# A change to a kernel

A Trainium2 kernel in raw Bass. Each change is traced through the code before it is run; then its result is given, and at the end why.

## The inputs

The reference program's inputs, by name, type and shape:

~~~text
x: float32 [8, 56, 256]
ctx_512: float32 [8, 1500, 64]
L0_xattn_Wq: float32 [2048, 256]
L0_xattn_w_kc_q: float32 [16, 128, 192]
L0_xattn_w_kc_kv: float32 [16, 128, 64]
L0_xattn_W_qr: float32 [16, 192, 64]
L0_xattn_W_kr: float32 [16, 64, 64]
L0_xattn_Wo: float32 [256, 2048]
L0_ffn_W1: float32 [7, 256, 256]
L0_ffn_Wg: float32 [7, 256, 256]
L0_ffn_W2: float32 [7, 256, 256]
L0_ffn_Ws1: float32 [256, 256]
L0_ffn_Wsg: float32 [256, 256]
L0_ffn_Ws2: float32 [256, 256]
L0_ffn_gate_w: float32 [256, 7]
L0_ffn_gate_b: float32 [7]
L0_ffn_biases: float32 [7]
~~~

## The kernel

This version passes the check below. Parts that the changes do not touch are left out, as marked.

~~~python
from contextlib import ExitStack
import numpy as np
import concourse.bass as bass
from concourse import mybir
F32 = mybir.dt.float32
F16 = mybir.dt.float16
ALU = mybir.AluOpType
ACT = mybir.ActivationFunctionType
X_AXIS = mybir.AxisListType.X
BATCH, SEQ, DM = 8, 56, 256
KEYS, DC = 1500, 64
HEADS, DK, DCQ, RANK = 16, 128, 192, 64
PAIRS = HEADS // 2
TOK = BATCH * SEQ
HALF = PAIRS * SEQ
ROWS = 2 * HALF
KP, KT_N = 125, 12
STEPS = 2 * KT_N
RT = ROWS // 128
MXQ = 3
MXC = KEYS // MXQ
WARM_UP = 9
CHUNKS = RT * MXQ
RING = 12
TT, TP = 4, 112
EXPERTS, ROUTED, TOP_K, HID = 8, 7, 3, 256
LN_EPS = 1e-5
KT_AFTER = 2
TAIL_AFTER = 3
QS = 16.0
WS, HS = 64.0, 16.0
EW = 3 * 2 * HID
W_PARTS = 3
FIRST_ORDER = [0, 4, 1, 5, 2, 6, 3]
POOL_TILES = [0, 1, 2, 4, 6, 8, 10]
DVE_TILES = [t for t in range(KT_N) if t not in POOL_TILES]
POOL_ADDS, DVE_ADDS = 2 * (len(POOL_TILES) - 1), 2 * (len(DVE_TILES) - 1)
def max_chunks_at(k):
    return [c for c in range(CHUNKS) if 3 + c * 17 // CHUNKS == k]
def high_at(c):
    return (7, 9, 12) if c < 7 else (6, 8, 10)
def low_at(c):
    return (9, 21, 23) if c < 7 else (9, 12, 14)
def adds_after(tiles, t, j):
    i = max(tiles.index(t), 1)
    return 2 * (i - 1) + j + 1
def build(nc, x, ctx, wqr, wkr, kcq, wq, kckv, wo, w_exp, gate_w, gate_b, biases, before, cos, sin, out):
    es = ExitStack()
    with es:
        def sb(name, shape, dt=F32):
            return es.enter_context(nc.sbuf_tensor(name, shape, dt))
        def sem(name):
            return es.enter_context(nc.semaphore(name))
        Q_hi = sb("Q_hi", [128, BATCH * ROWS], F16)
        Q_lo = sb("Q_lo", [128, BATCH * ROWS], F16)
        K_both = [sb(f"K_both{i}", [128, KT_N, KP], F16) for i in range(2)]
        K_hi1 = [sb(f"K_hi1{i}", [128, KT_N, KP], F16) for i in range(2)]
        V = [sb(f"V{i}", [KP, KT_N, DC]) for i in range(2)]
        roped = sb("roped", [KP, KT_N, DC])
        rot = sb("rot", [KP, KT_N, DC])
        K_split = sb("K_split", [KP, KT_N, 2 * DC], F16)
        kv = sb("kv", [128, BATCH, KT_N * DC])
        cs = sb("cs", [KP, 2, KT_N * DC])
        W = sb("W", [128, 12288])
        Wq = W[:, 0:4096].rearrange("p (h d) -> p h d", h=HEADS)
# ... lines 66 to 71 left out
        G = sb("G", [128, 11776])
# ... lines 73 to 82 left out
        xn1 = G[0:TP, 9728:10752].rearrange("p (i d) -> p i d", i=TT)
        Pr = G[0:KP, 0:RING * HALF].rearrange("p (s n) -> p s n", s=RING)
        o = RING * HALF
        acc_dve = [G[0:KP, o + i * ROWS:o + (i + 1) * ROWS].rearrange("p (j n) -> p j n", j=2) for i in range(2)]
        o += 2 * ROWS
        acc_pool = [G[0:KP, o + i * ROWS:o + (i + 1) * ROWS].rearrange("p (j n) -> p j n", j=2) for i in range(2)]
        ctx_raw = sb("ctx_raw", [128, HALF])
        sums = sb("sums", [128, HALF])
        sums_thin = sb("sums_thin", [128, 7])
        recip_thin = sb("recip_thin", [128, 7])
        recip_row = sb("recip_row", [2, HALF])
        recip = sb("recip", [128, HALF])
        ctxT = sb("ctxT", [128, PAIRS, TP])
        VF = sb("VF", [128, PAIRS, DM])
# ... lines 97 to 103 left out
        mx = sb("mx", [128, RT])
        mx16 = sb("mx16", [128, RT], F16)
        ident = sb("ident", [128, 128])
        ident16 = sb("ident16", [128, 128], F16)
# ... lines 108 to 125 left out
        banks = [es.enter_context(nc.psum_tensor(f"bank{i}", [128, 512], F32)) for i in range(8)]
        MX, ST, PV, AUX = banks[0:2], banks[2:5], banks[5], banks[6:8]
        VF_BANKS = [banks[i] for i in (4, 5, 2, 3)]
# ... lines 129 to 134 left out
        fold_made, fold_act, fold_dve, q_made, q0_hi_ready, q0_lo_ready, q_copied, q_staged, q_lo_staged, q1_spread, q_spread, vf_made, vf_ready = (
            sem(n) for n in ("fold_made", "fold_act", "fold_dve", "q_made", "q0_hi_ready", "q0_lo_ready", "q_copied", "q_staged",
                             "q_lo_staged", "q1_spread", "q_spread", "vf_made", "vf_ready"))
        rope_ready, k_hi_ready, k_lo_ready, kt_made, kt_ready, k_hi1_copied, v_copied = (
            sem(n) for n in ("rope_ready", "k_hi_ready", "k_lo_ready", "kt_made", "kt_ready", "k_hi1_copied", "v_copied"))
        mx_made, mx_read, mx_whole, mx16_ready, m_made, m_ready = (
            sem(n) for n in ("mx_made", "mx_read", "mx_whole", "mx16_ready", "m_made", "m_ready"))
        st_made, exp_done, pv_done, ctx_saved, dve_added, pool_added = (
            sem(n) for n in ("st_made", "exp_done", "pv_done", "ctx_saved", "dve_added", "pool_added"))
        sum_merged, w_hi_ready, w_lo_ready, sum_made, sum_saved, sum_thin, recip_done, recip_rowed, recip_wide, ctx_ready, proj_made, x1_ready = (
            sem(n) for n in ("sum_merged", "w_hi_ready", "w_lo_ready", "sum_made", "sum_saved", "sum_thin", "recip_done", "recip_rowed", "recip_wide",
# ... lines 146 to 150 left out
        def batches(eng, body):
            body(0, 0)
            with eng.Fori(0, 2) as n:
                body(n, 1)
                body(n, 2)
            for b in (5, 6, 7):
                body(0, b)
        def first(n, c):
            return c == 0
        def has_next(n, c):
            return c < 7
        def has_rope(n, c):
            return c < 6
        @block.sync
        def _(sp):
            sp.dma_start(Wqr, wqr).then_inc(in_fold1, 16)
            sp.wait_ge(clear_ready, 1)
            for j in range(2):
                sp.dma_start(Wkr[64 * j:64 * j + 64, :, 64 * j:64 * j + 64], wkr[64 * j:64 * j + 64]).then_inc(in_fold1, 16)
            sp.dma_start(Kcq, kcq).then_inc(in_fold2, 16)
            sp.dma_start(x_sb[:], x.rearrange("(i p) d -> p i d", p=TP)).then_inc(in_x, 16)
            sp.dma_start(Wq, wq.rearrange("(h k) d -> k h d", k=DK)).then_inc(in_wq, 16)
            sp.dma_start(kv[0:KP, 0, :], ctx[0].rearrange("(p t) c -> p (t c)", p=KP)).then_inc(in_kv0, 16)
            sp.dma_start(cs[:, 0, :], cos).then_inc(in_cs, 16)
            sp.dma_start(cs[:, 1, :], sin).then_inc(in_cs, 16)
            sp.dma_start(kv[0:KP, 1, :], ctx[1].rearrange("(p t) c -> p (t c)", p=KP)).then_inc(in_kv1, 16)
            sp.dma_start(Kckv, kckv).then_inc(in_vfold, 16)
            sp.dma_start(WoT, wo).then_inc(in_vfold, 16)
            for b in range(2, BATCH):
                sp.dma_start(kv[0:KP, b, :], ctx[b].rearrange("(p t) c -> p (t c)", p=KP)).then_inc(in_kvs, 16)
            sp.dma_start(gw[:], gate_w).then_inc(in_gate, 16)
            sp.dma_start(gb[:], gate_b).then_inc(in_gate, 16)
            sp.dma_start(bi[:], biases).then_inc(in_gate, 16)
            sp.dma_start(bef[:], before).then_inc(in_gate, 16)
            def copy_v(n, c):
                b = 2 * n + c
                sp.wait_ge(rope_ready, b + 1)
                if c >= 2:
                    sp.wait_ge(pv_done, KT_N * (b - 1))
                sp.dma_start(V[c % 2][:], roped[:]).then_inc(v_copied, 16)
            def copy_k(n, c):
                b = 2 * n + c
                sp.wait_ge(kt_ready, 2 * (b + 1))
                sp.dma_start(K_hi1[c % 2][0:64], K_both[c % 2][0:64]).then_inc(k_hi1_copied, 16)
            def load_expert(n, c):
                b = 2 * n + c
                if c >= 1:
                    sp.wait_ge(w_lo_ready, W_PARTS * b)
                sp.dma_start(raw_w, w_exp[bass.ds(b, 1)].rearrange("e p n -> (e p) n")).then_inc(in_experts, 16)
            copy_v(0, 0)
            copy_k(0, 0)
            Qh, Ql = (q[:, ROWS:].rearrange("p (b j n) -> p b j n", b=BATCH - 1, j=2) for q in (Q_hi, Q_lo))
            Sh, Sl = (q[:, HALF:].rearrange("p (b n) -> p b n", b=BATCH - 1) for q in (stage_hi, stage_lo))
            sp.wait_ge(q_staged, PAIRS)
            for of, spread in ((slice(0, 1), q1_spread), (slice(1, BATCH - 1), q_spread)):
                for j in range(2):
                    for to in range(2):
                        sp.dma_start(Qh[64 * to:64 * to + 64, of, j], Sh[64 * j:64 * j + 64, of]).then_inc(spread, 16)
            sp.wait_ge(q_lo_staged, PAIRS)
            for j in range(2):
                sp.dma_start(Ql[0:64, :, j], Sl[64 * j:64 * j + 64]).then_inc(q_spread, 16)
            sp.wait_ge(q1_spread, 4 * 16)
            sp.wait_ge(q_spread, 6 * 16)
            sp.wait_ge(vf_ready, PAIRS)
            def normaliser(n, c):
                b = 2 * n + c
                sp.wait_ge(sum_saved, b + 1)
                for j in range(2):
                    sp.dma_start(sums_thin[64 * j:64 * j + 64, :], sums[64 * j:64 * j + 1, :]).then_inc(sum_thin, 16)
                sp.wait_ge(recip_done, b + 1)
                for j in range(2):
                    sp.dma_start(recip_row[j:j + 1, :], recip_thin[64 * j:64 * j + 64, :]).then_inc(recip_rowed, 16)
                sp.wait_ge(recip_rowed, 32 * (b + 1))
                for j in range(2):
                    sp.dma_start(recip[64 * j:64 * j + 64, :],
                                 recip_row[j:j + 1, :].unsqueeze(1).to_broadcast([1, 64, HALF])).then_inc(recip_wide, 16)
            def body(n, c):
                if has_next(n, c):
                    copy_v(n, c + 1)
                load_expert(n, c)
                if has_next(n, c):
                    copy_k(n, c + 1)
                if not first(n, c):
                    normaliser(n, c - 1)
            batches(sp, body)
# ... lines 236 to 241 left out
        def _(pool):
# ... lines 243 to 252 left out
            for i in range(2):
                nc.gpsimd.memset(K_hi1[i][64:128], 0.0)
            nc.gpsimd.memset(Q_lo[64:128, :].bitcast(F32), 0.0).then_inc(clear_ready, 1)
            pool.wait_ge(clear_ready, 2)
            for i in range(2):
# ... lines 258 to 260 left out
            def rope(n, c):
                b = 2 * n + c
                raw = kvf[0:KP, bass.ds(b * (KT_N * DC), KT_N * DC)].rearrange("p (t c) -> p t c", c=DC)
                cosv, sinv = (cs[:, i, :].rearrange("p (t c) -> p t c", c=DC) for i in range(2))
                pool.wait_ge(v_copied, 16 * b)
                pool.wait_ge(k_lo_ready, b)
                nc.gpsimd.tensor_tensor(roped[:], raw, cosv, ALU.mult)
                h = DC // 2
                nc.gpsimd.tensor_tensor(rot[:, :, 0:h], raw[:, :, h:DC], sinv[:, :, 0:h], ALU.mult)
                nc.gpsimd.tensor_tensor(rot[:, :, h:DC], raw[:, :, 0:h], sinv[:, :, h:DC], ALU.mult).then_inc(pool_seq, 1)
                pool.wait_ge(pool_seq, 1 + b)
                nc.gpsimd.tensor_tensor(roped[:], roped[:], rot[:], ALU.add).then_inc(rope_ready, 1)
            def low(n, c):
                b = 2 * n + c
                pool.wait_ge(k_hi_ready, b + 1)
                nc.gpsimd.tensor_tensor(K_split[:, :, DC:2 * DC], roped[:], K_split[:, :, 0:DC], ALU.subtract)\
                    .then_inc(k_lo_ready, 1)
            def add(n, c, i, j):
                b = 2 * n + c
                t = POOL_TILES[i]
                pool.wait_ge(exp_done, STEPS * b + 2 * t + j + 1)
                to = acc_pool[c % 2][:, j, :]
                if i == 1:
                    a = Pr[:, (2 * POOL_TILES[0] + j) % RING, :]
                else:
                    a = to
                    pool.wait_ge(pool_added, POOL_ADDS * b + 2 * (i - 1) + j - 1)
                nc.gpsimd.tensor_tensor(to, a, Pr[:, (2 * t + j) % RING, :], ALU.add).then_inc(pool_added, 1)
# ... lines 289 to 291 left out
            for p in range(PAIRS):
                pool.wait_ge(q_staged, p + 1)
                part = slice(SEQ * p, SEQ * p + SEQ)
                hi, lo, q = (v.rearrange("q (b n) -> q b n", b=BATCH)[:, 1:, part] for v in (stage_hi, stage_lo, stage_q))
                nc.gpsimd.tensor_tensor(lo, q, hi, ALU.subtract).then_inc(q_lo_staged, 1)
            low(0, 1)
            pool.wait_ge(in_kvs, 16 * (BATCH - 2))
            def body(n, c):
                for j in range(2):
                    add(n, c, 1, j)
                if has_rope(n, c):
                    rope(n, c + 2)
                for i in range(2, len(POOL_TILES)):
                    if i == len(POOL_TILES) - 1 and has_rope(n, c):
                        low(n, c + 2)
                    for j in range(2):
                        add(n, c, i, j)
            batches(pool, body)
        @block.scalar
        def _(act):
            def copy(to, of, **k):
                return nc.scalar.activation(to, of, ACT.Copy, **k)
            def k_hi(n, c):
                b = 2 * n + c
                act.wait_ge(rope_ready, b + 1)
                if c >= 1:
                    act.wait_ge(kt_made, 2 * b)
                copy(K_split[:, :, 0:DC], roped[:]).then_inc(k_hi_ready, 1)
            def kt(n, c, i):
                b = 2 * n + c
                act.wait_ge(kt_made, 2 * b + i + 1)
                of = AUX[i][:, :].bitcast(F16).rearrange("p (t k) -> p t k", k=128)[:, 0:6, 0:KP]
                copy(K_both[c % 2][:, 6 * i:6 * i + 6, :], of).then_inc(kt_ready, 1)
            def m_row(n, c, j):
                b = 2 * n + c
                act.wait_ge(m_made, 2 * b + j + 1)
                copy(Q_lo[64:65, bass.ds(b * ROWS + j * HALF, HALF)], AUX[j][64:65, 0:HALF]).then_inc(m_ready, 1)
            def w_high(n, c, i):
                b = 2 * n + c
                act.wait_ge(in_experts, 16 * (b + 1))
                part = EW // W_PARTS
                copy(W_hi_flat[:, bass.ds(b * EW + i * part, part)], raw_w[:, i * part:(i + 1) * part], scale=WS)\
                    .then_inc(w_hi_ready, 1)
            def save_ctx(n, c):
                b = 2 * n + c
                act.wait_ge(pv_done, KT_N * (b + 1))
                if c >= 1:
                    act.wait_ge(ctx_ready, b)
                copy(ctx_raw[:], PV[:, 0:HALF]).then_inc(ctx_saved, 1)
            def save_sums(n, c):
                b = 2 * n + c
                act.wait_ge(sum_made, b + 1)
                if c >= 1:
                    act.wait_ge(sum_thin, 32 * b)
                copy(sums[:], AUX[0][:, 0:HALF]).then_inc(sum_saved, 1)
            def norm(g):
                act.wait_ge(var_ready, g + 2)
                nc.scalar.activation(std[:, 2 * g:2 * g + 2], rstd[:, 2 * g:2 * g + 2], ACT.Sqrt).then_inc(std_ready, 1)
            def spread_x(g):
                act.wait_ge(xt_made, TT + g + 1)
                for to in (x_hi, xnT):
                    for i in range(2):
                        last = copy(to[:, :, TP * (2 * g + i):TP * (2 * g + i + 1)],
                                    banks[6][:, 2 * TP * i:2 * TP * (i + 1)].rearrange("p (c n) -> p c n", c=2))
                last.then_inc(xt_act, 1)
            def gate_exp(g):
                act.wait_ge(logits_shifted, g + 1)
                nc.scalar.activation(gate["exp"], gate["shifted"], ACT.Exp).then_inc(gexp_done, 1)
# ... lines 360 to 362 left out
            for s in range(5):
                for p in range(0, PAIRS, 2 if s < 4 else 1):
                    act.wait_ge(fold_made, PAIRS * s + p + 1)
                    to, of = fold_to[s](p)
                    if len(to.shape) == 3:
                        of = of.rearrange("p (c n) -> p c n", c=2)
                    copy(to, of).then_inc(fold_act, 1)
                if s == 0:
                    act.wait_ge(var_ready, 1)
# ... lines 372 to 375 left out
                if s == 2:
                    for i in (0, 2):
                        act.wait_ge(xt_made, i + 1)
                        copy(xnT[:, :, TP * i:TP * i + TP], banks[i][:, 0:2 * TP].rearrange("p (c n) -> p c n", c=2))\
                            .then_inc(xt_act, 1)
            for p in range(PAIRS):
                act.wait_ge(q_made, p + 1)
                of = banks[2 + p % 6]
                for j in range(2):
                    for to in range(2):
                        last = copy(Q_hi[64 * to:64 * to + 64, HALF * j + SEQ * p:HALF * j + SEQ * p + SEQ],
                                    of[64 * j:64 * j + 64, 0:SEQ], scale=QS)
                last.then_inc(q0_hi_ready, 1)
                q, hi = (v.rearrange("q (b n) -> q b n", b=BATCH)[:, :, SEQ * p:SEQ * p + SEQ] for v in (stage_q, stage_hi))
                of = of[:, 0:TOK].rearrange("q (b s) -> q b s", b=BATCH)
                copy(q, of, scale=QS).then_inc(q_copied, 1)
                copy(hi[:, 1:], of[:, 1:], scale=QS).then_inc(q_staged, 1)
                if p == KT_AFTER:
                    for i in range(2):
                        kt(0, 0, i)
            k_hi(0, 1)
            for p in range(PAIRS):
                act.wait_ge(vf_made, p + 1)
                copy(VF[:, p], VF_BANKS[p % 4][:, 0:DM]).then_inc(vf_ready, 1)
            for j in range(2):
                m_row(0, 0, j)
            def body(n, c):
                b = 2 * n + c
                for k in range(STEPS):
                    act.wait_ge(st_made, STEPS * b + k + 1)
                    if not (first(n, c) and k < RING):
                        bb, kk = (b, k - RING) if k >= RING else (b - 1, k - RING + STEPS)
                        act.wait_ge(pv_done, KT_N * bb + kk // 2 + 1)
                        t, j = kk // 2, kk % 2
                        if t in POOL_TILES:
                            act.wait_ge(pool_added, POOL_ADDS * bb + adds_after(POOL_TILES, t, j))
                        else:
                            act.wait_ge(dve_added, DVE_ADDS * bb + adds_after(DVE_TILES, t, j))
                    nc.scalar.activation(Pr[:, k % RING, :], ST[k % 3][0:KP, 0:HALF], ACT.Exp, scale=1.0 / QS)\
                        .then_inc(exp_done, 1)
                    if k < 2 and has_next(n, c):
                        kt(n, c + 1, k)
                    if k == 2 and not first(n, c):
                        save_ctx(n, c - 1)
                    if k == 7 and not first(n, c):
                        save_sums(n, c - 1)
                    if k in high_at(c):
                        w_high(n, c, high_at(c).index(k))
                    if k == 13 and has_rope(n, c):
                        k_hi(n, c + 2)
                    if k in (21, 22) and has_next(n, c):
                        m_row(n, c + 1, k - 21)
                    if c == 7:
                        if k == 9:
                            norm(0)
                        if k == 14:
                            spread_x(0)
                        if k == 18:
                            gate_exp(0)
            batches(act, body)
            save_ctx(0, 7)
            for u in range(2 * EXPERTS):
                act.wait_ge(up_made, u + 1)
                if u >= 1:
                    act.wait_ge(h_made, u)
                nc.scalar.activation(silu_sb, banks[2 * (u % 2)][:, 0:4 * TP], ACT.Silu, scale=1.0 / WS).then_inc(silu_done, 1)
                act.wait_ge(h_made, u + 1)
                if u >= 2:
                    act.wait_ge(down_made, u - 1)
                copy(h_hi[u % 2].rearrange("p c n -> p (c n)"), h_sb).then_inc(h_hi_ready, 1)
                if u == 0:
                    save_sums(0, 7)
# ... lines 448 to 453 left out
        def _(dve):
            chain = [0]
            def link(ins):
                chain[0] += 1
                ins.then_inc(dve_seq, 1)
                dve.wait_ge(dve_seq, chain[0])
            def norm(tiles):
                lo, hi = tiles[0], tiles[-1] + 1
                for i in tiles:
                    last = nc.vector.bn_stats(stats[:, i, :], x_sb[:, i, :])
                link(last)
                for i in tiles:
                    last = nc.vector.bn_aggr(mv[:, i, :], stats[:, i, :])
                link(last)
                nc.vector.tensor_scalar(rstd[:, lo:hi], mv[:, lo:hi, 1], LN_EPS, None, ALU.add).then_inc(var_ready, 1)
            def normalise(tiles, k, xn):
                lo, hi = tiles[0], tiles[-1] + 1
                dve.wait_ge(std_ready, k + 1)
                link(nc.vector.reciprocal(rstd[:, lo:hi], std[:, lo:hi]))
                for i in tiles:
                    last = nc.vector.tensor_scalar(xn[:, i, :], x_sb[:, i, :], mv[:, i, 0:1], rstd[:, i:i + 1],
                                                   ALU.subtract, ALU.mult)
                last.then_inc(xn_ready, 1)
# ... lines 477 to 499 left out
            h = DC // 2
            nc.vector.tensor_tensor(roped[:], raw, cosv, ALU.mult)
            nc.vector.tensor_tensor(rot[:, :, 0:h], raw[:, :, h:DC], sinv[:, :, 0:h], ALU.mult)
            link(nc.vector.tensor_tensor(rot[:, :, h:DC], raw[:, :, 0:h], sinv[:, :, h:DC], ALU.mult))
            nc.vector.tensor_tensor(roped[:], roped[:], rot[:], ALU.add).then_inc(rope_ready, 1)
            dve.wait_ge(k_hi_ready, 1)
            nc.vector.tensor_tensor(K_split[:, :, DC:2 * DC], roped[:], K_split[:, :, 0:DC], ALU.subtract).then_inc(k_lo_ready, 1)
            def reduce_chunk(n, c, i, of=None):
                b = 2 * n + c
                dve.wait_ge(mx_made, CHUNKS * b + i + 1)
                r, q = divmod(i if of is None else of, MXQ)
                nc.vector.tensor_reduce(mx_part[:, r, q:q + 1], MX[(c + i) % 2][:, 0:MXC],
                                        X_AXIS, ALU.max).then_inc(mx_read, 1)
            def maxima(n, c):
                b = 2 * n + c
                dve.wait_ge(mx_read, CHUNKS * (b + 1))
                nc.vector.tensor_reduce(mx[:], mx_part[:], X_AXIS, ALU.max).then_inc(mx_whole, 1)
                dve.wait_ge(mx_whole, b + 1)
                nc.vector.tensor_scalar(mx16[:], mx[:], 1.0 / QS, None, ALU.mult).then_inc(mx16_ready, 1)
            def add(n, c, t, j):
                b = 2 * n + c
# ... lines 521 to 531 left out
            def merge(n, c):
                b = 2 * n + c
                dve.wait_ge(pool_added, POOL_ADDS * (b + 1))
                dve.wait_ge(dve_added, DVE_ADDS * (b + 1))
                nc.vector.tensor_tensor(acc_dve[c % 2], acc_dve[c % 2], acc_pool[c % 2], ALU.add).then_inc(sum_merged, 1)
            def w_low(n, c, i):
                b = 2 * n + c
                dve.wait_ge(w_hi_ready, W_PARTS * b + i + 1)
                part = EW // W_PARTS
                at = bass.ds(b * EW + i * part, part)
                nc.vector.scalar_tensor_tensor(W_lo_flat[:, at], raw_w[:, i * part:(i + 1) * part], WS, W_hi_flat[:, at],
                                               ALU.mult, ALU.subtract).then_inc(w_lo_ready, 1)
            def reciprocals(n, c):
                b = 2 * n + c
                dve.wait_ge(sum_thin, 32 * (b + 1))
                nc.vector.reciprocal(recip_thin[:], sums_thin[:]).then_inc(recip_done, 1)
            def context(n, c):
                b = 2 * n + c
                dve.wait_ge(recip_wide, 32 * (b + 1))
                dve.wait_ge(ctx_saved, b + 1)
                at = SEQ * (c % 2)
                nc.vector.tensor_tensor(ctxT[:, :, at:at + SEQ], ctx_raw[:].rearrange("p (h s) -> p h s", h=PAIRS),
                                        recip[:].rearrange("p (h s) -> p h s", h=PAIRS), ALU.mult).then_inc(ctx_ready, 1)
            def residual(tile):
                dve.wait_ge(proj_made, tile + 1)
                at = x_flat[:, bass.ds(tile * DM, DM)]
                nc.vector.tensor_tensor(at, AUX[1][0:TP, 0:DM], at, ALU.add).then_inc(x1_ready, 1)
            def first_rows(i):
                for q in range(MXQ):
                    reduce_chunk(0, 0, MXQ * i + q, MXQ * FIRST_ORDER[i] + q)
# ... lines 562 to 600 left out
            def x_low(g):
                dve.wait_ge(xt_act, 2 + g + 1)
                for i in range(2):
                    part = slice(TP * (2 * g + i), TP * (2 * g + i + 1))
                    last = nc.vector.tensor_tensor(x_lo[:, :, part],
                                                   banks[6][:, 2 * TP * i:2 * TP * (i + 1)].rearrange("p (c n) -> p c n", c=2),
                                                   x_hi[:, :, part], ALU.subtract)
                last.then_inc(x_lo_ready, 1)
# ... lines 609 to 621 left out
            def body(n, c):
                for k in range(STEPS + 2):
                    if has_next(n, c):
                        for i in max_chunks_at(k):
                            reduce_chunk(n, c + 1, i)
                    if k >= 2 and (k - 2) // 2 in DVE_TILES:
                        add(n, c, (k - 2) // 2, k % 2)
                    if k == 10 and not first(n, c):
                        reciprocals(n, c - 1)
                    if k in low_at(c):
                        w_low(n, c, low_at(c).index(k))
                    if k == 15 and not first(n, c):
                        context(n, c - 1)
                    if k == 18 and c % 2 == 0 and not first(n, c):
                        residual(n + c // 2 - 1)
                    if k == 19 and has_next(n, c):
                        maxima(n, c + 1)
                    if c == 7:
                        if k == 6:
                            dve.wait_ge(x1_ready, 2)
                            norm((0, 1))
                        if k == 11:
                            normalise((0, 1), 1, xn2)
                        if k == 16:
                            x_low(0)
                        if k == 20:
                            gating(0)
                merge(n, c)
# ... lines 650 to 675 left out
            combine(2 * EXPERTS - 1)
        @block.tensor
        def _(pe):
            def folded(s, p):
                if s == 4:
                    pe.wait_ge(fold_act, 4 * s + p + 1)
                else:
                    pe.wait_ge(fold_act if p % 2 == 0 else fold_dve, 4 * s + p // 2 + 1)
            pe.wait_ge(consts_ready, 1)
            for i in range(WARM_UP):
                nc.tensor.matmul(banks[7][:, 0:128], ident[:], ident[:], start=True, stop=True)
            pe.wait_ge(in_fold1, 48)
            for p in range(PAIRS):
                for c in range(2):
                    last = nc.tensor.matmul(banks[p][0:96, 128 * c:128 * c + 128], Wqr[:, p, 96 * c:96 * c + 96],
                                            Wkr[:, p, :], start=True, stop=True)
                last.then_inc(fold_made, 1)
            pe.wait_ge(in_fold2, 16)
            for p in range(PAIRS):
                folded(0, p)
                for c in range(2):
                    for j in range(2):
                        last = nc.tensor.matmul(banks[p][64 * j:64 * j + 64, 0:128], A1[:, p, c, 64 * j:64 * j + 64],
                                                Kcq[:, p + PAIRS * j, c, :], start=(c == 0), stop=(c == 1))
                last.then_inc(fold_made, 1)
            for p in range(PAIRS):
                folded(1, p)
                nc.tensor.transpose(banks[p][:, 0:128], A2T[:, p, :], ident[:]).then_inc(fold_made, 1)
            pe.wait_ge(xn_ready, 1)
            for i in range(TT):
                folded(2, i)
                for c in range(2):
                    last = nc.tensor.transpose(banks[i][:, TP * c:TP * c + TP], xn1[:, i, 128 * c:128 * c + 128],
                                               ident[0:TP, 0:TP])
                last.then_inc(xt_made, 1)
            pe.wait_ge(in_wq, 16)
            for p in range(PAIRS):
                folded(2, p)
                if p < TT:
                    pe.wait_ge(xt_act if p % 2 == 0 else xt_dve, p // 2 + 1)
                for j in range(2):
                    last = nc.tensor.matmul(banks[p][64 * j:64 * j + 64, 0:DM], A2[:, p, 64 * j:64 * j + 64],
                                            Wq[:, p + PAIRS * j, :], start=True, stop=True)
                last.then_inc(fold_made, 1)
            for p in range(PAIRS):
                folded(3, p)
                for c in range(2):
                    last = nc.tensor.transpose(banks[p][:, 128 * c:128 * c + 128], A3T[:, p, 128 * c:128 * c + 128], ident[:])
                last.then_inc(fold_made, 1)
            def kt(n, c):
                b = 2 * n + c
                pe.wait_ge(k_lo_ready, b + 1)
                for t in range(KT_N):
                    to = AUX[t // 6][:, :].bitcast(F16)[:, 128 * (t % 6):128 * (t % 6) + KP]
                    last = nc.tensor.transpose(to, K_split[:, t, :], ident16[0:KP, 0:KP])
                    if t % 6 == 5:
                        last.then_inc(kt_made, 1)
            def max_chunk(n, c, i, of=None):
                b = 2 * n + c
                if i == 0:
                    pe.wait_ge(kt_ready, 2 * (b + 1))
                if not (c == 0 and i < 2):
                    pe.wait_ge(mx_read, CHUNKS * b + i - 1)
                r, q = divmod(i if of is None else of, MXQ)
                nc.tensor.matmul(MX[(c + i) % 2][:, 0:MXC], Q_hi[:, bass.ds(b * ROWS + 128 * r, 128)],
                                 K_both[c % 2][:, 4 * q:4 * q + 4, :].rearrange("p t k -> p (t k)"),
                                 start=True, stop=True).then_inc(mx_made, 1)
            def m_row(n, c):
                b = 2 * n + c
                pe.wait_ge(mx16_ready, b + 1)
                for j in range(2):
                    for r in range(RT):
                        lo, hi = max(128 * r, HALF * j), min(128 * r + 128, HALF * j + HALF)
                        if lo < hi:
                            last = nc.tensor.matmul(AUX[j][64:65, lo - HALF * j:hi - HALF * j], mx16[:, r:r + 1],
                                                    ident16[:, lo - 128 * r:hi - 128 * r], start=True, stop=True)
                    last.then_inc(m_made, 1)
            def pv(n, c, t):
                b = 2 * n + c
                pe.wait_ge(exp_done, STEPS * b + 2 * t + 2)
                if t == 0:
                    pe.wait_ge(v_copied, 16 * (b + 1))
                    if c >= 1:
                        pe.wait_ge(ctx_saved, b)
                for j in range(2):
                    last = nc.tensor.matmul(PV[64 * j:64 * j + 64, 0:HALF], V[c % 2][:, t, :], Pr[:, (2 * t + j) % RING, :],
                                            start=(t == 0), stop=(t == KT_N - 1))
                last.then_inc(pv_done, 1)
            def row_sums(n, c):
                b = 2 * n + c
                pe.wait_ge(sum_merged, b + 1)
                for j in range(2):
                    last = nc.tensor.matmul(AUX[0][64 * j:64 * j + 64, 0:HALF], ones[0:KP, :], acc_dve[c % 2][:, j, :],
                                            start=True, stop=True)
                last.then_inc(sum_made, 1)
            def project(n, c, parts):
                b = 2 * n + c
                if parts[0] == 0:
                    pe.wait_ge(ctx_ready, b + 1)
                for p in parts:
                    last = nc.tensor.matmul(AUX[1][0:TP, 0:DM], ctxT[:, p, :], VF[:, p, :], start=(p == 0), stop=(p == PAIRS - 1))
                if parts[-1] == PAIRS - 1:
                    last.then_inc(proj_made, 1)
            def first_rows(i, q):
                r = FIRST_ORDER[i]
                if q == 0:
                    heads = range(128 * r // SEQ, (128 * r + 127) // SEQ + 1)
                    pe.wait_ge(q0_hi_ready, max(h % PAIRS for h in heads) + 1)
                max_chunk(0, 0, MXQ * i + q, MXQ * r + q)
            for p in range(PAIRS):
                folded(4, min(p + 2, PAIRS - 1))
                if p == KT_AFTER + 1:
                    folded(4, PAIRS - 1)
                    kt(0, 0)
                if p in (4, 5):
                    pe.wait_ge(kt_ready, p - 3)
                if p >= 6:
                    pe.wait_ge(q_staged, p - 5)
                for c in range(2):
                    last = nc.tensor.matmul(banks[2 + p % 6][:, 0:TOK], A3[:, p, c, :], xnT[:, c, :],
                                            start=(c == 0), stop=(c == 1))
                    if p >= 3 and c == 0:
                        first_rows(p - 3, 0)
                last.then_inc(q_made, 1)
                if p >= 3:
                    first_rows(p - 3, 1)
                    first_rows(p - 3, 2)
            pe.wait_ge(in_vfold, 32)
            for p in range(PAIRS):
                if p < 4:
                    pe.wait_ge(q_staged, (3, 4, 7, 8)[p])
                else:
                    pe.wait_ge(vf_ready, p - 3)
                for j in range(2):
                    last = nc.tensor.matmul(VF_BANKS[p % 4][64 * j:64 * j + 64, 0:DM], Kckv[:, p + PAIRS * j, :],
                                            WoT[:, p + PAIRS * j, :], start=True, stop=True)
                last.then_inc(vf_made, 1)
                if p < 6:
                    first_rows(5 + p // 3, p % 3)
            pe.wait_ge(q_staged, 6)
            m_row(0, 0)
            pe.wait_ge(consts_ready, 2)
            pe.wait_ge(q0_lo_ready, PAIRS)
            pe.wait_ge(vf_ready, PAIRS)
            def transpose_x(g):
                pe.wait_ge(xn_ready, g + 2)
                for i in range(2):
                    for c in range(2):
                        last = nc.tensor.transpose(banks[6][:, TP * (2 * i + c):TP * (2 * i + c) + TP],
                                                   xn2[:, 2 * g + i, 128 * c:128 * c + 128], ident[0:TP, 0:TP])
                last.then_inc(xt_made, 1)
            def gate_logits(g):
                if g == 0:
                    pe.wait_ge(in_gate, 64)
                pe.wait_ge(xt_act, 2 + g + 1)
                pe.wait_ge(x1_ready, 3 + g)
                for i in range(2):
                    for c in range(2):
                        last = nc.tensor.matmul(banks[7][0:TP, 16 * i:16 * i + ROUTED],
                                                xnT[:, c, TP * (2 * g + i):TP * (2 * g + i + 1)], gw[:, c, :],
                                                start=(c == 0), stop=(c == 1))
                last.then_inc(gate_made, 1)
            def up(u):
                g, e = divmod(u, EXPERTS)
                if u >= 2:
                    pe.wait_ge(h_made, u - 1)
                at = slice(2 * TP * g, 2 * TP * (g + 1))
                for w in range(2):
                    for h in range(2):
                        terms = [(W, X, c) for c in range(2) for W, X in ((W_hi, x_hi), (W_hi, x_lo), (W_lo, x_hi))]
                        for n, (W, X, c) in enumerate(terms):
                            o = DM * (2 * w + c) + 128 * h
                            last = nc.tensor.matmul(banks[2 * (u % 2) + w][:, 2 * TP * h:2 * TP * (h + 1)],
                                                    W[:, e, o:o + 128], X[:, c, at], start=(n == 0), stop=(n == len(terms) - 1))
                last.then_inc(up_made, 1)
            def down(u):
                g, e = divmod(u, EXPERTS)
                pe.wait_ge(h_lo_ready, u + 1)
                if u >= 2:
                    pe.wait_ge(y_ready, 2 * (u - 1))
                for i in range(2):
                    terms = [(X, W, c) for c in range(2) for X, W in ((h_hi, W_hi), (h_hi, W_lo), (h_lo, W_hi))]
                    for n, (X, W, c) in enumerate(terms):
                        o = 4 * DM + DM * c
                        last = nc.tensor.matmul(banks[4 + u % 2][0:TP, DM * i:DM * i + DM], X[u % 2][:, c, TP * i:TP * i + TP],
                                                W[:, e, o:o + DM], start=(n == 0), stop=(n == len(terms) - 1))
                last.then_inc(down_made, 1)
            def body(n, c):
                b = 2 * n + c
                for k in range(STEPS):
                    t, j = divmod(k, 2)
                    rows = bass.ds(b * ROWS + HALF * j, HALF)
                    if k == 0:
                        pe.wait_ge(m_ready, 2 * (b + 1))
                        pe.wait_ge(k_hi1_copied, 16 * (b + 1))
                    if not (first(n, c) and k < 3):
                        pe.wait_ge(exp_done, STEPS * b + k - 2)
                    nc.tensor.matmul(ST[k % 3][0:KP, 0:HALF], K_both[c % 2][:, t, :], Q_hi[:, rows], start=True, stop=False)
                    nc.tensor.matmul(ST[k % 3][0:KP, 0:HALF], K_hi1[c % 2][:, t, :], Q_lo[:, rows], start=False, stop=True)\
                        .then_inc(st_made, 1)
                    if first(n, c) and k == 3:
                        pe.wait_ge(q1_spread, 4 * 16)
                    if first(n, c) and k == STEPS - 1:
                        pe.wait_ge(q_spread, 6 * 16)
                    if has_next(n, c):
                        if k == 0:
                            kt(n, c + 1)
                        for i in max_chunks_at(k)[:1]:
                            max_chunk(n, c + 1, i)
                    if k == 1 and not first(n, c):
                        pv(n, c - 1, KT_N - 1)
                    if j == 1 and t >= 1:
                        pv(n, c, t - 1)
                    if has_next(n, c):
                        for i in max_chunks_at(k)[1:]:
                            max_chunk(n, c + 1, i)
                    if k == 6 and not first(n, c):
                        if has_next(n, c):
                            pe.wait_ge(kt_ready, 2 * (b + 2))
                        row_sums(n, c - 1)
                    if k in (16, 17) and c % 2 == 0 and not first(n, c):
                        project(n, c - 1, range(4 * (k - 16), 4 * (k - 15)))
                    if c == 7 and k == 12:
                        pe.wait_ge(sum_saved, 7)
                        transpose_x(0)
                    if c == 7 and k == 17:
                        gate_logits(0)
                    if k == 21 and has_next(n, c):
                        if not first(n, c):
                            pe.wait_ge(sum_saved, b)
                        m_row(n, c + 1)
            batches(pe, body)
            pv(0, 7, KT_N - 1)
            pe.wait_ge(w_lo_ready, W_PARTS * EXPERTS)
            pe.wait_ge(x_lo_ready, 1)
            up(0)
            pe.wait_ge(x_lo_ready, 1)
            row_sums(0, 7)
            pe.wait_ge(ctx_saved, BATCH)
            for u in range(2 * EXPERTS):
                if u == TAIL_AFTER:
                    project(0, 7, range(PAIRS))
                if u == EXPERTS - 2:
                    transpose_x(1)
                    gate_logits(1)
                if u == EXPERTS - 1:
# ... lines 922 to 925 left out
def rotary_tables():
    inv_freq = np.float32(1.0) / np.float32(10000.0) ** (np.arange(0, DC, 2, dtype=np.float32) / np.float32(DC))
    angle = np.arange(KEYS, dtype=np.float32)[:, None] * inv_freq[None, :]
    sin, cos = (np.repeat(f(angle), 2, axis=-1).astype(np.float32) for f in (np.sin, np.cos))
    sin[:, :DC // 2] *= -1
    return [np.ascontiguousarray(a.reshape(KP, KT_N * DC)) for a in (cos, sin)]
def kernel(**inputs):
    import concourse.bacc as bacc
# ... lines 934 to 936 left out
    def by_pair(w):
        return lay(w.reshape(2, PAIRS, w.shape[1], w.shape[2]).transpose(0, 2, 1, 3).reshape(2 * w.shape[1], PAIRS, -1))
# ... lines 939 to 960 left out
    args = [nc.dram_tensor(f"in_{n}", v.shape, mybir.dt.from_np(v.dtype), kind="ExternalInput").ap() for n, v in arrays.items()]
    out = nc.dram_tensor("out", (TOK, DM), F32, kind="ExternalOutput").ap()
# ... lines 963 to 966 left out
~~~

## The check

Each version is built for the chip and then run in the instruction-level simulator with its race detector on. The run must end, and the outputs must be finite and agree with the reference within bounds. A version can fail by a data race, a semaphore race, a deadlock, NaN or inf, wrong values, a read of memory that it has not written, or a refusal by the build. The simulator fills memory that was never written with NaN and refuses most reads of bytes that still belong to an earlier tile. The race detector takes semaphore waits and drains, with what follows from them, as order. Queue order serves between TensorE's matmuls and transposes, except in the row-tile case below; on another engine it does not order a compute instruction's write after an earlier compute instruction's read, whatever the distance. It also counts as data races, when nothing orders them, two engines on one PSUM bank and 32-partition quadrant, reads included; two matmuls from different row tiles of one tiling mode into one bank and quadrant; and two Pool instructions in which different Q7 cores both read or both write the same 16 partitions, the cores being counted from each operand's start partition. A wait on an engine's compute instruction covers its earlier compute instructions. Most reads of SBUF or PSUM bytes last written under another tensor's name are refused, padding included.

## Change 1, to the kernel above

~~~diff
--- before.py
+++ after.py
@@ -25,7 +25,7 @@
 TT, TP = 4, 112
 EXPERTS, ROUTED, TOP_K, HID = 8, 7, 3, 256
 LN_EPS = 1e-5
-KT_AFTER = 2
+KT_AFTER = 1
 TAIL_AFTER = 3
 QS = 16.0
 WS, HS = 64.0, 16.0
@@ -176,18 +176,19 @@
             sp.dma_start(kv[0:KP, 1, :], ctx[1].rearrange("(p t) c -> p (t c)", p=KP)).then_inc(in_kv1, 16)
             sp.dma_start(Kckv, kckv).then_inc(in_vfold, 16)
             sp.dma_start(WoT, wo).then_inc(in_vfold, 16)
+            def copy_v(n, c):
+                b = 2 * n + c
+                sp.wait_ge(rope_ready, b + 1)
+                if c >= 2:
+                    sp.wait_ge(pv_done, KT_N * (b - 1))
+                sp.dma_start(V[c % 2][:], roped[:]).then_inc(v_copied, 16)
+            copy_v(0, 0)
             for b in range(2, BATCH):
                 sp.dma_start(kv[0:KP, b, :], ctx[b].rearrange("(p t) c -> p (t c)", p=KP)).then_inc(in_kvs, 16)
             sp.dma_start(gw[:], gate_w).then_inc(in_gate, 16)
             sp.dma_start(gb[:], gate_b).then_inc(in_gate, 16)
             sp.dma_start(bi[:], biases).then_inc(in_gate, 16)
             sp.dma_start(bef[:], before).then_inc(in_gate, 16)
-            def copy_v(n, c):
-                b = 2 * n + c
-                sp.wait_ge(rope_ready, b + 1)
-                if c >= 2:
-                    sp.wait_ge(pv_done, KT_N * (b - 1))
-                sp.dma_start(V[c % 2][:], roped[:]).then_inc(v_copied, 16)
             def copy_k(n, c):
                 b = 2 * n + c
                 sp.wait_ge(kt_ready, 2 * (b + 1))
@@ -197,7 +198,6 @@
                 if c >= 1:
                     sp.wait_ge(w_lo_ready, W_PARTS * b)
                 sp.dma_start(raw_w, w_exp[bass.ds(b, 1)].rearrange("e p n -> (e p) n")).then_inc(in_experts, 16)
-            copy_v(0, 0)
             copy_k(0, 0)
             Qh, Ql = (q[:, ROWS:].rearrange("p (b j n) -> p b j n", b=BATCH - 1, j=2) for q in (Q_hi, Q_lo))
             Sh, Sl = (q[:, HALF:].rearrange("p (b n) -> p b n", b=BATCH - 1) for q in (stage_hi, stage_lo))
@@ -322,10 +322,10 @@
                 act.wait_ge(kt_made, 2 * b + i + 1)
                 of = AUX[i][:, :].bitcast(F16).rearrange("p (t k) -> p t k", k=128)[:, 0:6, 0:KP]
                 copy(K_both[c % 2][:, 6 * i:6 * i + 6, :], of).then_inc(kt_ready, 1)
-            def m_row(n, c, j):
+            def m_row(n, c, j, at):
                 b = 2 * n + c
                 act.wait_ge(m_made, 2 * b + j + 1)
-                copy(Q_lo[64:65, bass.ds(b * ROWS + j * HALF, HALF)], AUX[j][64:65, 0:HALF]).then_inc(m_ready, 1)
+                copy(Q_lo[64:65, bass.ds(b * ROWS + j * HALF, HALF)], at[j][64:65, 0:HALF]).then_inc(m_ready, 1)
             def w_high(n, c, i):
                 b = 2 * n + c
                 act.wait_ge(in_experts, 16 * (b + 1))
@@ -398,7 +398,7 @@
                 act.wait_ge(vf_made, p + 1)
                 copy(VF[:, p], VF_BANKS[p % 4][:, 0:DM]).then_inc(vf_ready, 1)
             for j in range(2):
-                m_row(0, 0, j)
+                m_row(0, 0, j, MX)
             def body(n, c):
                 b = 2 * n + c
                 for k in range(STEPS):
@@ -424,7 +424,7 @@
                     if k == 13 and has_rope(n, c):
                         k_hi(n, c + 2)
                     if k in (21, 22) and has_next(n, c):
-                        m_row(n, c + 1, k - 21)
+                        m_row(n, c + 1, k - 21, AUX)
                     if c == 7:
                         if k == 9:
                             norm(0)
@@ -722,14 +722,14 @@
                 for c in range(2):
                     last = nc.tensor.transpose(banks[p][:, 128 * c:128 * c + 128], A3T[:, p, 128 * c:128 * c + 128], ident[:])
                 last.then_inc(fold_made, 1)
-            def kt(n, c):
-                b = 2 * n + c
-                pe.wait_ge(k_lo_ready, b + 1)
-                for t in range(KT_N):
+            def kt(n, c, i):
+                b = 2 * n + c
+                if i == 0:
+                    pe.wait_ge(k_lo_ready, b + 1)
+                for t in range(6 * i, 6 * i + 6):
                     to = AUX[t // 6][:, :].bitcast(F16)[:, 128 * (t % 6):128 * (t % 6) + KP]
                     last = nc.tensor.transpose(to, K_split[:, t, :], ident16[0:KP, 0:KP])
-                    if t % 6 == 5:
-                        last.then_inc(kt_made, 1)
+                last.then_inc(kt_made, 1)
             def max_chunk(n, c, i, of=None):
                 b = 2 * n + c
                 if i == 0:
@@ -740,14 +740,14 @@
                 nc.tensor.matmul(MX[(c + i) % 2][:, 0:MXC], Q_hi[:, bass.ds(b * ROWS + 128 * r, 128)],
                                  K_both[c % 2][:, 4 * q:4 * q + 4, :].rearrange("p t k -> p (t k)"),
                                  start=True, stop=True).then_inc(mx_made, 1)
-            def m_row(n, c):
+            def m_row(n, c, at):
                 b = 2 * n + c
                 pe.wait_ge(mx16_ready, b + 1)
                 for j in range(2):
                     for r in range(RT):
                         lo, hi = max(128 * r, HALF * j), min(128 * r + 128, HALF * j + HALF)
                         if lo < hi:
-                            last = nc.tensor.matmul(AUX[j][64:65, lo - HALF * j:hi - HALF * j], mx16[:, r:r + 1],
+                            last = nc.tensor.matmul(at[j][64:65, lo - HALF * j:hi - HALF * j], mx16[:, r:r + 1],
                                                     ident16[:, lo - 128 * r:hi - 128 * r], start=True, stop=True)
                     last.then_inc(m_made, 1)
             def pv(n, c, t):
@@ -786,7 +786,8 @@
                 folded(4, min(p + 2, PAIRS - 1))
                 if p == KT_AFTER + 1:
                     folded(4, PAIRS - 1)
-                    kt(0, 0)
+                    kt(0, 0, 0)
+                    kt(0, 0, 1)
                 if p in (4, 5):
                     pe.wait_ge(kt_ready, p - 3)
                 if p >= 6:
@@ -813,7 +814,9 @@
                 if p < 6:
                     first_rows(5 + p // 3, p % 3)
             pe.wait_ge(q_staged, 6)
-            m_row(0, 0)
+            m_row(0, 0, MX)
+            kt(0, 1, 0)
+            kt(0, 1, 1)
             pe.wait_ge(consts_ready, 2)
             pe.wait_ge(q0_lo_ready, PAIRS)
             pe.wait_ge(vf_ready, PAIRS)
@@ -865,8 +868,9 @@
                 for k in range(STEPS):
                     t, j = divmod(k, 2)
                     rows = bass.ds(b * ROWS + HALF * j, HALF)
+                    if k < 2:
+                        pe.wait_ge(m_ready, 2 * b + k + 1)
                     if k == 0:
-                        pe.wait_ge(m_ready, 2 * (b + 1))
                         pe.wait_ge(k_hi1_copied, 16 * (b + 1))
                     if not (first(n, c) and k < 3):
                         pe.wait_ge(exp_done, STEPS * b + k - 2)
@@ -878,8 +882,8 @@
                     if first(n, c) and k == STEPS - 1:
                         pe.wait_ge(q_spread, 6 * 16)
                     if has_next(n, c):
-                        if k == 0:
-                            kt(n, c + 1)
+                        if k < 2 and not first(n, c):
+                            kt(n, c + 1, k)
                         for i in max_chunks_at(k)[:1]:
                             max_chunk(n, c + 1, i)
                     if k == 1 and not first(n, c):
@@ -903,7 +907,7 @@
                     if k == 21 and has_next(n, c):
                         if not first(n, c):
                             pe.wait_ge(sum_saved, b)
-                        m_row(n, c + 1)
+                        m_row(n, c + 1, AUX)
             batches(pe, body)
             pv(0, 7, KT_N - 1)
             pe.wait_ge(w_lo_ready, W_PARTS * EXPERTS)
~~~

### Trace

1. The diff, in order:
 - `KT_AFTER` 2→1: moves batch 0's K transposes (PE) and their ACT copies by one q-pair; banks 6 and 7, `kt_made`, `kt_ready`.
 - SP: `copy_v` and `copy_v(0, 0)` move ahead of the `kv` loads 2..7 and the gate loads; `rope_ready`, `v_copied`, `in_kvs`, `in_gate`.
 - ACT `m_row` takes `at`: `MX` (banks 0, 1) for batch 0, `AUX` (banks 6, 7) otherwise.
 - PE `kt` is split into halves `i`; one `kt_made` each; `k_lo_ready` is awaited only for `i == 0`.
 - PE `m_row` takes `at`; batch 0 uses `MX`.
 - PE calls `kt(0, 1, 0)` and `kt(0, 1, 1)` before the main body.
 - Body: `m_ready` is awaited as `2 * b + k + 1` at k = 0, 1; `kt(n, c + 1, k)` runs at k = 0, 1, and not in the first batch.

2. `KT_AFTER = 1`, banks. At PE p=2, `folded(4, PAIRS - 1)` waits `fold_act` ≥ 4*4+7+1 = 24. ACT gives 4 per stage for s<4 (16) and 8 at s=4, so 24 means that every stage-4 bank, 6 and 7 included, has been read. The transposes then write banks 6 and 7. The q matmuls use bank 2+p%6: p=0,1 use 2,3; p=2 uses 4; p=4 and 5 use 6 and 7. Those last two wait `kt_ready` ≥ 1 and ≥ 2, so the K copies are out first. ACT reading banks 2 and 3 meets no transpose.

3. `KT_AFTER = 1`, can it stall? ACT does p=0,1 (`q_made` 1, 2, issued by PE before its p=2), then awaits `kt_made` 1 and 2. PE at p=2 awaits `k_lo_ready` ≥ 1, from DVE after `k_hi_ready` ≥ 1. The printed q loop on ACT holds no `k_hi(0,0)`, and the earlier arrangement also needed it before the copies, so it stands in the omitted lines before that loop. DVE's omitted lines ahead of the rope cannot be inspected; no printed line makes the rope depend on a third q-pair. At p=3, `first_rows(0, 0)` needs `q0_hi_ready` ≥ 3 (heads 0..2) and `kt_ready` ≥ 2. ACT's p=2 needs `q_made` 3, issued at the end of PE's p=2. There is no cycle in the printed lines.

4. SP move. Does `copy_v(0, 0)` block a load that its own wait needs? It waits `rope_ready` ≥ 1, from DVE's batch 0 rope, which uses `kv[.., 0, :]` and `cs`. Those loads, and `x`, `wq` and the folds' weights, are issued above it. Only `kv` 2..7 and the gate tensors are delayed. Pool awaits `in_kvs` ≥ 96 after `low(0, 1)`, and batch 1's load is still earlier. `in_gate` ≥ 64 is awaited by PE at c=7. The DMA source `roped` is complete at `rope_ready`, and Pool's rope waits `v_copied` ≥ 16*b before rewriting it. V[0] has no earlier reader. Closed.

5. `m_row(0, 0, MX)`, the write. Can DVE still be reducing banks 0 and 1? PE awaits `mx16_ready` ≥ 1; DVE increments that after `dve.wait_ge(mx_read, CHUNKS * (b + 1))`, that is 21 reductions complete. So both banks are idle. The output is partition 64, M=1, columns 0..447: j=0 takes r=0..3 and j=1 takes r=3..6 (448-512 up to 896), so all 448 columns that ACT copies are written. The same shapes are legal in any bank.

6. `m_row(0, 0, MX)`, the read against the next write. ACT reads MX[0] after `m_made` ≥ 1 and MX[1] after ≥ 2; PE's j=1 matmuls meanwhile write bank 1, not bank 0. The next writer of MX is `max_chunk(0, 1, 0)`, bank (1+0)%2 = 1. Its wait `mx_read` ≥ 20 says nothing of ACT. Does something else order it? `max_chunks_at(k)` starts at k=3, and body(0,0) at k=1 has awaited `m_ready` ≥ 2. Both ACT copies are complete then; chunk 1 into bank 0 is covered likewise. DVE reads MX again only after `mx_made` ≥ 22, later still.

7. `kt(0, 1, ·)` before the body. The last content of banks 6 and 7 is q pairs 4 and 5, read by ACT for `Q_hi`, `stage_q`, `stage_hi`. `pe.wait_ge(q_staged, 6)` stands above, and the VF loop's p=3 already awaited 8. VF uses banks 4, 5, 2, 3. Could DVE read banks 6 and 7 for `q0_lo`? Its lines are left out; PE already reuses bank 2 at p=6 on `q_staged` alone, and `q_copied` marks the staged copy. `m_row(0,0)` no longer writes AUX, so its ACT read cannot collide there.

8. Its inputs. `k_lo_ready` ≥ 2 comes from Pool's `low(0, 1)`, after `k_hi_ready` ≥ 2 from ACT's `k_hi(0, 1)`. That stands before ACT's VF loop and needs `kt_made` ≥ 2 and `rope_ready` ≥ 2. Pool needs `q_staged` 1..8 first; all q matmuls are already issued. None of these waits on PE's body, so there is no cycle. `K_split` is not rewritten until `k_hi(0, 2)`, which waits `kt_made` ≥ 4.

9. Readers of that output: ACT at body(0,0) k=0, 1 waits `kt_made` ≥ 3, 4 and fills `K_both[1]`, never read before. PE's next AUX write is `m_row(0, 1, AUX)` at k=21, after `mx16_ready` ≥ 2. That follows max chunks which awaited `kt_ready` ≥ 4, so the copies are done.

10. The weaker `m_ready`, middle trip b=3. k=0 awaits 7: ACT has read AUX[0] and written Q_lo row 64, columns of j=0. The k=0 score reads exactly those columns, and `kt(.., 0)` writes only AUX[0]. k=1 awaits 8: then AUX[1] and the j=1 columns are safe for the score and `kt(.., 1)`. ACT writing j=1 columns during k=0 is disjoint from the read. The increments are in ACT order, so each value has one meaning.

11. Split `kt` in the loop. `i == 1` skips `k_lo_ready`; the same engine awaited it at k=0. Half 0 ends at t=5 in bank 6, half 1 at t=11 in bank 7, giving `kt_made` 2(b+1)+1 and +2, as ACT's waits at k=0, 1 expect. ACT's k=1 exp needs the k=1 score, which PE issues before half 1; PE's k=1 needs only earlier exps and ACT's earlier `m_row` copies (`m_ready`). `row_sums` at k=6 waits `kt_ready` ≥ 2(b+2), both halves, before touching AUX[0]; `project` follows. `K_both` of the other parity was last read by batch b-1's scores, earlier than the awaited transposes, and its K_hi1 DMA was awaited at that batch's k=0.

12. Last trip, c=7: no `kt`. k=1 awaits `m_ready` ≥ 16 before `row_sums` at k=6 and `transpose_x(0)` at k=12 use bank 6. All printed calls of `kt` and `m_row` carry the new arguments. No memory grows.

13. Weighing: no fault follows from the printed lines. The riskiest new access is ACT's read of MX against `max_chunk(0, 1, 0)`, closed by `pe.wait_ge(m_ready, 2 * b + k + 1)` at k=1. The residual doubt lies in DVE's omitted opening lines. The forecast is a pass.

Verdict before the run: it passes the check (chance of passing: 92 in 100).

### Result

The version passed the check.

## Why change 1 passed

A near version failed with a data race:

~~~text
PsumBankConflict: PSUM bank conflict (core 0): PE WRITE(bank7) and the earlier Activation READ(bank7) both use PSUM bank 7, partitions 64-95, and nothing orders them: the earlier instruction is Activation instruction #120 and engine PE is only synchronized with Activation instructions through #118.
Prior Instruction I-887 : ACT Activation wait:S[m_made]>=4 out=[dt.float16@Q_lo_set+460096:[[7168, 1], [1, 448]]] in=[dt.float32@bank7_set+32768:[[512, 1], [1, 448]], 0, 1, 0] func=ActivationFunctionType.Copy  update:S[m_ready]++1
[cut]
~~~

From that version to this one:

~~~diff
--- before.py
+++ after.py
@@ -723,12 +723,12 @@
                     last = nc.tensor.transpose(banks[p][:, 128 * c:128 * c + 128], A3T[:, p, 128 * c:128 * c + 128], ident[:])
                 last.then_inc(fold_made, 1)
-            def kt(n, c):
-                b = 2 * n + c
-                pe.wait_ge(k_lo_ready, b + 1)
-                for t in range(KT_N):
+            def kt(n, c, i):
+                b = 2 * n + c
+                if i == 0:
+                    pe.wait_ge(k_lo_ready, b + 1)
+                for t in range(6 * i, 6 * i + 6):
                     to = AUX[t // 6][:, :].bitcast(F16)[:, 128 * (t % 6):128 * (t % 6) + KP]
                     last = nc.tensor.transpose(to, K_split[:, t, :], ident16[0:KP, 0:KP])
-                    if t % 6 == 5:
-                        last.then_inc(kt_made, 1)
+                last.then_inc(kt_made, 1)
             def max_chunk(n, c, i, of=None):
                 b = 2 * n + c
@@ -787,5 +787,6 @@
                 if p == KT_AFTER + 1:
                     folded(4, PAIRS - 1)
-                    kt(0, 0)
+                    kt(0, 0, 0)
+                    kt(0, 0, 1)
                 if p in (4, 5):
                     pe.wait_ge(kt_ready, p - 3)
@@ -815,5 +816,6 @@
             pe.wait_ge(q_staged, 6)
             m_row(0, 0, MX)
-            kt(0, 1)
+            kt(0, 1, 0)
+            kt(0, 1, 1)
             pe.wait_ge(consts_ready, 2)
             pe.wait_ge(q0_lo_ready, PAIRS)
@@ -881,6 +883,6 @@
                         pe.wait_ge(q_spread, 6 * 16)
                     if has_next(n, c):
-                        if k == 0 and not first(n, c):
-                            kt(n, c + 1)
+                        if k < 2 and not first(n, c):
+                            kt(n, c + 1, k)
                         for i in max_chunks_at(k)[:1]:
                             max_chunk(n, c + 1, i)
~~~

The place most easily broken is bank 7 (`AUX[1]`) at the top of the bodies of batches 1 to 6. ACT's `m_row`, issued at k = 22 of the body before, reads row 64 of `AUX[1]`, and PE's next K transposes overwrite that bank. The weakened wait `pe.wait_ge(m_ready, 2 * b + k + 1)` covers only the `AUX[0]` copy at k = 0 and both copies at k = 1. The change therefore also splits the transposes: `kt(n, c + 1, k)` writes bank 6 at k = 0 and bank 7 only at k = 1.

The near version ran the whole `kt(n, c + 1)` at k = 0. Its message shows an ACT copy with `wait:S[m_made]>=4` reading bank 7, which is batch 1, j = 1. PE was synchronised only through #118, and the read is #120. #118 is likely the j = 0 copy, with the k = 22 exp between them. The PE instruction is not named; it is likely a `t >= 6` transpose.

The old kernel was protected by `pe.wait_ge(m_ready, 2 * (b + 1))` at k = 0.

The deciding rule, in the task's check and the message, is that two engines on one bank and quadrant need an order. The Trainium skill's PSUM page agrees: a TensorE write colliding with a ScalarE read raises an error and mostly corrupts the read. The near version was not run on a chip.

The trace in hindsight. The forecast was right. Step 10 decided it: for b = 3, k = 0 awaits 7 and half 0 writes only `AUX[0]`; k = 1 awaits 8 before half 1. Recounted for the message's batch, b = 1, the values are 3 and 4, and the near version wrote bank 7 after 3.

Step 13 ranked the `MX` read as riskiest, while the near run failed on the bank 7 read that step 10 had closed.

Steps 3 and 4 leaned on omitted lines for the first rope and `k_hi(0, 0)`, and step 7 on unseen DVE reads of banks 6 and 7. The pass settles these for the simulator: no hang and no reported race.

To carry over. When one wait for several readers is split into a wait per step, check that each step writes only the PSUM banks whose readers that step's smaller count covers.
